# A change to a kernel

A Trainium2 kernel in raw Bass. Each change is traced through the code before it is run; then its result is given, and at the end why.

## The inputs

The reference program's inputs, by name, type and shape:

~~~text
x: float32 [8, 256, 256]
ctx_1024: float32 [8, 256, 256]
mask_BxS2_if1: int32 [8, 256]
mask_Bx1xS2_ik0: int32 [8, 1, 256]
g_xattn: float32 [4]
g_ffn: float32 [4]
L0_xattn_Wq: float32 [256, 256]
L0_xattn_Wk: float32 [256, 256]
L0_xattn_Wv: float32 [256, 256]
L0_xattn_Wcq: float32 [256, 256]
L0_xattn_Wck: float32 [256, 256]
L0_xattn_Wcv: float32 [256, 256]
L0_xattn_gamma: float32 [256]
L0_xattn_beta: float32 [256]
L0_xattn_W1: float32 [256, 256]
L0_xattn_b1: float32 [256]
L0_ffn_router_W: float32 [256, 15]
L0_ffn_router_b: float32 [15]
L0_ffn_sW1: float32 [256, 256]
L0_ffn_sb1: float32 [256]
L0_ffn_sW2: float32 [256, 256]
L0_ffn_sb2: float32 [256]
L0_ffn_eW1: float32 [15, 256, 256]
L0_ffn_eb1: float32 [15, 256]
L0_ffn_eW2: float32 [15, 256, 256]
L0_ffn_eb2: float32 [15, 256]
L1_xattn_Wq: float32 [256, 256]
L1_xattn_bq: float32 [256]
L1_xattn_Wk: float32 [256, 256]
L1_xattn_bk: float32 [256]
L1_xattn_Wv: float32 [256, 256]
L1_xattn_bv: float32 [256]
L1_xattn_Wo: float32 [256, 256]
L1_xattn_bo: float32 [256]
L1_ffn_gate_w: float32 [8, 256]
L1_ffn_expert_gate: float32 [8, 704, 256]
L1_ffn_expert_up: float32 [8, 704, 256]
L1_ffn_expert_down: float32 [8, 256, 704]
L1_ffn_shared_gate: float32 [704, 256]
L1_ffn_shared_up: float32 [704, 256]
L1_ffn_shared_down: float32 [256, 704]
L2_xattn_Wq: float32 [256, 256]
L2_xattn_bq: float32 [256]
L2_xattn_Wk: float32 [256, 256]
L2_xattn_bk: float32 [256]
L2_xattn_Wv: float32 [256, 256]
L2_xattn_bv: float32 [256]
L2_xattn_Wo: float32 [256, 256]
L2_xattn_bo: float32 [256]
L2_ffn_ln_gamma: float32 [256]
L2_ffn_ln_beta: float32 [256]
L2_ffn_Wr: float32 [8, 256]
L2_ffn_W12: float32 [8, 2048, 256]
L2_ffn_W3: float32 [8, 256, 1024]
L3_xattn_ln_gamma: float32 [256]
L3_xattn_ln_beta: float32 [256]
L3_xattn_w_q: float32 [256, 1024]
L3_xattn_w_kv: float32 [256, 2048]
L3_xattn_w_out: float32 [1024, 256]
L3_xattn_b_out: float32 [256]
L3_xattn_gate: float32 [1]
L3_ffn_shared_up: float32 [1, 256, 1024]
L3_ffn_shared_down: float32 [1, 1024, 256]
L3_ffn_routed_up: float32 [8, 256, 1024]
L3_ffn_routed_down: float32 [8, 1024, 256]
L3_ffn_router_w: float32 [256, 8]
~~~

## The kernel

This version passes the check below. Parts that the changes do not touch are left out, as marked.

~~~python
from contextlib import ExitStack
import numpy as np
import concourse.bass as bass
from concourse import mybir
from concourse.alu_op_type import AluOpType as ALU
F32 = mybir.dt.float32
F32R = mybir.dt.float32r
BF16 = mybir.dt.bfloat16
I32 = mybir.dt.int32
ACT = mybir.ActivationFunctionType
AX = mybir.AxisListType
P = 128
B = 8
S = 256
D = 256
N = B * S
T = N // P
KC = D // P
# ... lines 19 to 74 left out
    def sb(self, name, shape, dt=F32):
        return self.ctx.enter_context(self.nc.sbuf_tensor(f"{self.name}_{name}", shape, dt))
# ... lines 77 to 81 left out
def moe_phase(nc, G, name, layer, E, K, FC, glu, func, shared, w_dram, rw_dram, rb_dram=None,
# ... lines 83 to 86 left out
    JT = 4 if FC == 2 else 2
# ... lines 88 to 97 left out
    NS = max(FC, 8) if JT == 4 else FC
# ... lines 99 to 102 left out
    per_slot = CI // NS
    assert CI % NS == 0 and ROWS <= XROWS
# ... lines 105 to 107 left out
    with ExitStack() as ctx:
        A = Alloc(nc, ctx, name)
        sb, ps, sem = A.sb, A.ps, A.sem
# ... lines 111 to 115 left out
        with ExitStack() as c2:
# ... lines 117 to 147 left out
            with nc.Block() as block:
# ... lines 149 to 163 left out
                def _(act):
# ... lines 165 to 191 left out
                    act.activation(ex[:, :, :], t1[:, :, :], ACT.Exp).then_inc(exped, 1)
# ... lines 193 to 202 left out
                def _(pe):
# ... lines 204 to 234 left out
                    for s in range(T - 1, 0, -1):
                        pe.matmul(rank[:, s:T, :], G["ones_bf"][:, :], Mb[:, 0:T - s, :], start=(s == T - 1), stop=False,
                                  skip_group_check=True)
                    pe.matmul(rank[:, :, :], G["before_bf"][:, :], Mb[:, :, :], start=False, stop=True, skip_group_check=True)
                    for t in range(T):
                        mm = pe.matmul(cntp, G["ones_bf"][:, :], Mb[:, t, :], start=(t == 0), stop=(t == T - 1), skip_group_check=True)
                    mm.then_inc(rank_ready, 1)
                @block.vector
                def _(v):
                    def bc_e(a):
                        return a[:, :].rearrange("p (t o) -> p t o", o=1).broadcast_to([P, T, E])
                    def stats_of(g, src, done):
                        r8 = slice(8 * g, 8 * g + 8)
# ... lines 248 to 369 left out
        with ExitStack() as c2:
            M = Alloc(nc, c2, name + "m")
            raw = [M.sb(f"raw{s}", [P, CW]) for s in range(NS)]
            whi = [M.sb(f"whi{s}", [P, WW], F32R) for s in range(NS)]
            wlo = [M.sb(f"wlo{s}", [P, WW], F32R) for s in range(NS)]
            b12 = [M.sb(f"b12_{s}", [P, 1 + P]) for s in range(NS)] if biases else None
# ... lines 376 to 386 left out
            w_in = [M.sem(f"w_in{s}") for s in range(NS)]
# ... lines 388 to 400 left out
            def jobs_of(t):
                return list(enumerate(jobs))[t * per_tile:(t + 1) * per_tile]
# ... lines 403 to 420 left out
            def split_lo(e, i, lo, hi, c):
                s = c % NS
                wait(e, b_ok if biases else w_hi, i, lo, CI, c + 1)
                wait(e, h_used, i, lo, CI, c - NS + 1)
                e.tensor_tensor(wlo[s][:, :], raw[s][:, 0:WW], whi[s][:, :].bitcast(F32), ALU.subtract).then_inc(
                    w_lo_v if in_shared(i, lo, hi, c // FC) else w_lo_p, 1)
            with nc.Block() as block:
                @block.sync
                def _(sp):
                    def load_w(i, lo, hi, c, expert):
                        s = c % NS
                        src = w_dram[expert, c % FC] if isinstance(expert, int) else \
                            w_dram[bass.ds(expert, 1), c % FC].rearrange("o p w -> (o p) w")
                        sem, a, b = of_lo(i, lo, hi, c - NS)
# ... lines 435 to 451 left out
                    first = [expert_of(0, 0, 0, j) for j in range((NS - 1) // FC + 1)]
                    for c in range(NS):
# ... lines 454 to 461 left out
                    def body(i, lo, hi):
                        known = {}
                        for c in range(CI):
# ... lines 465 to 472 left out
                            if is_job(lo, hi, (c + NS) // FC):
                                tj = (c + NS) // FC
                                if tj not in known:
                                    known[tj] = expert_of(i, lo, hi, tj)
                                load_w(i, lo, hi, c + NS, known[tj])
# ... lines 478 to 527 left out
                def _(act):
                    def split_hi(i, lo, hi, c):
                        s = c % NS
                        wait(act, w_in[s], i, lo, 16 * per_slot, 16 * (c // NS + 1))
                        wait(act, h_used, i, lo, CI, c - NS + 1)
# ... lines 533 to 547 left out
                    def body(i, lo, hi):
                        for c in range(CI):
# ... lines 550 to 556 left out
                            else:
                                wait(act, h_ready, i, lo, CI, c - RG + 1)
                                if biases:
                                    wait(act, b_ok, i, lo, CI, c + 1)
                                    act.activation(h_f[c % RG][:, :], gu[c % RG][:, 0:BS], func, bias=b12[c % NS][:, 0:1]).then_inc(act_done, 1)
# ... lines 562 to 572 left out
                    for n, (src, hi_, lo_) in enumerate(jobs):
# ... lines 574 to 576 left out
                def _(v):
# ... lines 578 to 581 left out
                    def take_b(i, lo, hi, c):
                        s = c % NS
                        wait(v, w_hi, i, lo, CI, c + 1)
                        wait(v, h_used, i, lo, CI, c - NS + 1)
                        v.tensor_copy(b12[s][:, :], raw[s][:, WW:CW]).then_inc(b_ok, 1)
                    def y_bias(i, lo, hi, job):
# ... lines 588 to 590 left out
                        for cj in range(FC):
                            s = (job * FC + cj) % NS
# ... lines 593 to 647 left out
                def _(pe):
# ... lines 649 to 656 left out
                    def first_product(i, lo, hi, c):
                        j, cj = divmod(c, FC)
                        q, s = j % 2, c % NS
# ... lines 660 to 671 left out
                    def second_product(i, lo, hi, c):
                        j, cj = divmod(c, FC)
                        q, s = j % 2, c % NS
# ... lines 675 to 678 left out
                        for t in range(BT):
                            h = (hh[0][c % RG][:, t * P:(t + 1) * P], hh[1][c % RG][:, t * P:(t + 1) * P])
                            mm = mm3(pe, yp[q][:, t * D:(t + 1) * D], h, w, cj == 0 and t == 0, cj == FC - 1 and t == BT - 1,
                                     skip_group_check=True)
# ... lines 683 to 715 left out
def setup_phase(nc, G, I):
    with ExitStack() as ctx:
        A = Alloc(nc, ctx, "set")
        loaded = A.sem("loaded")
        before = A.sb("before", [P, P])
        g8 = A.sb("g8", [P, 8])
        with nc.Block() as block:
            @block.sync
            def _(sp):
                sp.dma_start(G["x"][:, :, :], I["x"].rearrange("b (t p) d -> p (b t) d", p=P)).then_inc(loaded, 16)
                for q, name in enumerate(("g_xattn", "g_ffn")):
# ... lines 727 to 767 left out
def moe_layer(nc, G, I, layer, jobs=()):
# ... lines 769 to 834 left out
def load_split(nc, name, jobs, st_cols, loads=None, vector_first=None, scalar_first=None, pool_work=None):
    with ExitStack() as ctx:
# ... lines 837 to 841 left out
        with nc.Block() as block:
            @block.sync
            def _(sp):
                if loads:
                    loads(sp)
                for n, (src, hi, lo) in enumerate(jobs):
# ... lines 848 to 851 left out
            def _(act):
                if scalar_first:
                    scalar_first(act)
                for n, (src, hi, lo) in enumerate(jobs):
# ... lines 856 to 858 left out
            def _(v):
                if vector_first:
                    vector_first(v)
                for n, (src, hi, lo) in enumerate(jobs):
# ... lines 863 to 868 left out
def head_weights(A, dh, weights):
    HD, OC = 16 * dh, 2 if dh == 16 else 8
# ... lines 871 to 881 left out
def heads_phase(nc, G, I, name, layer, dh, weights, w, mask=None, rotary=False, inner=None, biases=None, gate=None):
    H = 16
# ... lines 884 to 886 left out
    OC = NGR
# ... lines 888 to 890 left out
    if small:
        ROUNDS = [(3, "nT", 0), (4, "q", 0), (5, "k", 0), (8, "v", 0), (9, "qT", 0), (10, "kT", 0), (11, "qT", 1), (12, "kT", 1),
                  (13, "qT", 2), (14, "kT", 2), (15, "qT", 3), (15, "kT", 3)]
        OWN = []
    else:
        ROUNDS = [(4, "nT", 0), (5, "nT", 1), (6, "qT", 0), (7, "kT", 0), (8, "qT", 1), (9, "kT", 1), (10, "V0", 0), (10, "qT", 2),
# ... lines 897 to 902 left out
    with ExitStack() as ctx:
        A = Alloc(nc, ctx, name)
        sb, ps, sem = A.sb, A.ps, A.sem
# ... lines 906 to 999 left out
        if small:
            QT, KT = sb("QT", [P, 8, S], F32R), sb("KT", [P, 8, S], F32R)
# ... lines 1002 to 1005 left out
        else:
            KT = hl("KT", [P, 8, S])
            V = hl("V", [P, TB, HD])
        p_sb = [sb(f"p{q}", [P, TB, S]) for q in range(4)]
        nm, rs, ri = (sb(n, [P, 4, TB]) for n in ("nm", "rs", "ri"))
        pT = [[sb(f"pT{h}{q}", [P, KC, S], F32R) for q in range(4)] for h in ("hi", "lo")]
        OT = hl("OT", [P, OC, S])
        s_ps = [ps(f"s{q}", [P, TB, S]) for q in range(2)]
        t_ps = [ps(f"t{q}", [P, KC, S]) for q in range(2)]
# ... lines 1015 to 1017 left out
        s_ready, m_ready, e_done, r_done, n_done, t_ready, ph_done, pl_done, pv_done, oh_done, ol_done, out_ready, x_done = (
            sem(n) for n in ("s_ready", "m_ready", "e_done", "r_done", "n_done", "t_ready", "ph_done", "pl_done", "pv_done",
# ... lines 1020 to 1026 left out
        def rounds_at(h, last):
            return [(pos, kind, part) for pos, (slot, kind, part) in enumerate(body_rounds(last)) if slot == h]
        def laid_at(h, h_q, h_k, last):
            kind = {h_q: "q", h_k: "k"}.get(h) if small and not last else None
            return [(pos, k, part) for pos, (_, k, part) in enumerate(BODY) if k == kind]
        def done_by(kind, part=0):
# ... lines 1033 to 1049 left out
        with nc.Block() as block:
# ... lines 1051 to 1069 left out
            def _(pe):
                def scores(i, lo, s):
# ... lines 1072 to 1077 left out
                    wait(pe, e_done, i, lo, H, s - 1)
                    if small:
                        b = i + s // H
                        row = mask16[:, b, :, :] if isinstance(b, int) else mask16[:, bass.ds(b, 1), :, :].rearrange("p o t s -> p (o t) s")
                        pe.matmul(s_ps[q][:, :, :], ident16[:, :], row if rotary else row.broadcast_to([P, TB, S]), start=True, stop=False,
                                  skip_group_check=True)
                    for t in range(TB):
                        if small:
                            r = 64 * (h % 2)
                            mm = pe.matmul(s_ps[q][:, t, :], QT[r:r + 64, h // 2, t * P:(t + 1) * P], KT[r:r + 64, h // 2, :], start=False, stop=True,
                                           skip_group_check=True)
# ... lines 1089 to 1091 left out
                def turn_p(i, lo, s):
                    wait(pe, n_done, i, lo, H, s + 1)
                    wait(pe, pl_done, i, lo, H, s - 1)
                    for kc in range(KC):
                        for t in range(TB):
                            mm = pe.transpose(t_ps[s % 2][:, kc, t * P:(t + 1) * P], p_sb[s % 4][:, t, kc * P:(kc + 1) * P], ident[:, :])
                    mm.then_inc(t_ready, 1)
                def values(i, lo, s, last=False):
                    h = s % H
                    g = h // GH
                    if h % GH == 0:
                        wait(pe, ol_done, i, lo, NGR, (s // H) * NGR + g - 1)
                        if g == 1:
                            wait(pe, x_done, i, lo, 1, s // H)
                    wait(pe, pl_done, i, lo, H, s + 1)
                    if small:
                        if h == 0 or h == 8:
                            wait(pe, vh_done, i, lo, 2, 2 * (s // H) + 1 + h // 8)
                        out = o_ps[g % 2][:, 0:S]
                        for kc in range(KC):
                            for e in range(2):
                                mm = pe.matmul(out, vp[:, kc, h // 4, P * (h % 4):P * (h % 4) + P], pT[e][s % 4][:, kc, :], start=(h % GH == 0 and kc == 0 and e == 0),
                                               stop=(h % GH == GH - 1 and kc == KC - 1 and e == 1))
                    else:
                        if h == 0:
                            wait(pe, rd_done, i, lo, NRD, PRO + (s // H - 1) * NRD + done_by("V0", 1))
                        if h == 8:
                            wait(pe, rd_done, i, lo, NRD, PRO + (s // H) * NRD + 1 + [r[1:] for r in body_rounds(last)].index(("V1", 1)))
                        out = o_ps[g % 2][:, (h % 2) * S:(h % 2 + 1) * S]
                        for kc in range(KC):
                            mm = mm3(pe, out, [a[:, kc, (h // 2) * P:(h // 2 + 1) * P] for a in V], [a[s % 4][:, kc, :] for a in pT],
                                     kc == 0, kc == KC - 1)
                    mm.then_inc(pv_done, 1)
                def project(i, lo, nxt):
                    wait(pe, ol_done, i, lo, NGR, (nxt + 1) * NGR)
                    out = o_ps[1][:, :].rearrange("p (t d) -> p t d", t=TB)
                    for t in range(TB):
                        for c in range(OC):
                            mm = mm3(pe, out[:, t, :], [a[:, c, t * P:(t + 1) * P] for a in OT], [a[:, c, :] for a in wo], c == 0, c == OC - 1)
# ... lines 1131 to 1182 left out
                for pos, (_, kind, part) in enumerate(ROUNDS):
# ... lines 1184 to 1186 left out
                def body(i, lo, hi):
                    last = hi == B - 1
                    for h in range(H):
# ... lines 1190 to 1194 left out
                        if not (lo == 0 and h < 2):
                            values(i, lo, h - 2, last)
# ... lines 1197 to 1199 left out
                values(B - 1, B - 1, H - 2, True)
                values(B - 1, B - 1, H - 1, True)
                project(B - 1, B - 1, 0)
            @block.scalar
            def _(act):
                def weights_of(i, lo, s):
# ... lines 1206 to 1208 left out
                    for t in range(TB):
                        ins = act.activation(p_sb[s % 4][:, t, :], src[:, t, :], ACT.Exp, bias=nm[:, s % 4, t:t + 1], scale=-1.0,
                                             accum_out=rs[:, s % 4, t:t + 1])
                    ins.then_inc(e_done, 1)
                def p_hi(i, lo, s):
                    wait(act, t_ready, i, lo, H, s + 1)
                    wait(act, pv_done, i, lo, H, s - 3)
                    act.activation(pT[0][s % 4][:, :, :], t_ps[s % 2][:, :, :], ACT.Copy).then_inc(ph_done, 1)
                def o_hi(i, lo, turn, g):
                    wait(act, pv_done, i, lo, H, turn * H + (g + 1) * GH)
                    if g == 0:
                        wait(act, out_ready, i, lo, 1, turn)
                    if small:
                        ins = act.activation(OT[0][:, g, :], o_ps[g % 2][:, 0:S], ACT.Copy)
                    else:
                        for e in range(2):
                            ins = act.activation(OT[0][64 * e:64 * e + 64, g, :], o_ps[g % 2][64 * e:64 * e + 64, e * S:(e + 1) * S], ACT.Copy)
                    ins.then_inc(oh_done, 1)
                def round_(i, lo, a, pos, kind, part):
# ... lines 1228 to 1260 left out
                    else:
                        half = 512 * (kind == "V1")
                        wait(act, pv_done, i, lo, H, H * batch - H + (16 if half else 8))
                        act.activation(V[0][:, part, half:half + 512], bank[:, :], ACT.Copy).then_inc(rd_hi, 1)
                def v_hi(i, lo, turn, half):
                    wait(act, v_ready, i, lo, 1, turn + 1)
                    wait(act, pv_done, i, lo, H, H * turn - H + 8 * half + 8)
# ... lines 1268 to 1270 left out
                for pos, (_, kind, part) in enumerate(ROUNDS):
# ... lines 1272 to 1296 left out
            def _(v):
                def max_of(i, lo, s):
                    wait(v, e_done, i, lo, H, s - 1)
                    wait(v, s_ready, i, lo, H, s + 1)
                    v.tensor_reduce(nm[:, s % 4, :], s_ps[s % 2][:, :, :], AX.X, ALU.min).then_inc(m_ready, 1)
                def inverse(i, lo, s):
                    wait(v, e_done, i, lo, H, s + 1)
                    v.reciprocal(ri[:, s % 4, :], rs[:, s % 4, :]).then_inc(r_done, 1)
                def p_lo(i, lo, s):
                    wait(v, ph_done, i, lo, H, s + 1)
                    v.tensor_tensor(pT[1][s % 4][:, :, :], t_ps[s % 2][:, :, :], pT[0][s % 4][:, :, :].bitcast(F32), ALU.subtract).then_inc(pl_done, 1)
                def o_lo(i, lo, turn, g):
                    wait(v, oh_done, i, lo, NGR, turn * NGR + g + 1)
                    if small:
                        ins = v.tensor_tensor(OT[1][:, g, :], o_ps[g % 2][:, 0:S], OT[0][:, g, :].bitcast(F32), ALU.subtract)
                    else:
                        for e in range(2):
                            r = slice(64 * e, 64 * e + 64)
                            ins = v.tensor_tensor(OT[1][r, g, :], o_ps[g % 2][r, e * S:(e + 1) * S], OT[0][r, g, :].bitcast(F32), ALU.subtract)
# ... lines 1316 to 1320 left out
                def round_(i, lo, a, pos, kind, part):
# ... lines 1322 to 1345 left out
                    elif kind == "qT":
                        for e in range(2):
                            r = slice(64 * e, 64 * e + 64)
                            heads = slice(4 * part + e, 4 * part + 4, 2)
# ... lines 1350 to 1367 left out
                for pos, (_, kind, part) in enumerate(ROUNDS):
# ... lines 1369 to 1403 left out
            def _(pool):
                def normalize(i, lo, s):
                    wait(pool, r_done, i, lo, H, s + 1)
                    pool.tensor_tensor(p_sb[s % 4][:, :, :], p_sb[s % 4][:, :, :],
                                       ri[:, s % 4, :].rearrange("p (t o) -> p t o", o=1).broadcast_to([P, TB, S]), ALU.mult).then_inc(n_done, 1)
# ... lines 1409 to 1452 left out
                    rotate_sum(0, 0, 0, kind)
                for s in range(LEAD - 1):
                    normalize(0, 0, s)
                def body(i, lo, hi):
                    for h in range(H):
                        if not (hi == B - 1 and h + 2 >= H):
                            normalize(i, lo, h + 2)
                        if h == 0 and hi < B - 1:
                            norm(i, lo, 1)
                        if rotary and h in (4, 6) and hi < B - 1:
                            rotate_products(i, lo, 1, "q" if h == 4 else "k")
                        if rotary and h in (5, 7) and hi < B - 1:
                            rotate_sum(i, lo, 1, "q" if h == 5 else "k")
                        if h == 9 and lo > 0:
                            add_bias(i, lo, -1)
                run_loop(pool, B, CUTS, body)
                add_bias(B - 1, B - 1, 0)
def small_phase(nc, G, I, name, layer, weights, w, mask, biases, rotary):
    H, dh, L = 16, 16, 8
    NS = B * H
    scale = 0.25
    NEG = -1.0e9 if rotary else -BIG
    QB = 384 if rotary else 512
    MC = 3 if rotary else 2
    plan = [(-4, "nT", 0), (-3, "q", 0), (-2, "k", 0), (1, "v", 0), (3, "qT", 0), (5, "kT", 0), (6, "qT", 1), (7, "kT", 1),
            (8, "qT", 2), (10, "kT", 2), (11, "qT", 3), (15, "kT", 3), (13, "mt", 0), (17, "mt", 1), (21, "mt", 2), (25, "mt", 3),
            (26, "OT", 0), (34, "OT", 1), (36, "out", 0)]
    ROUNDS = sorted(((16 * (b - 1) + at, kind, b, part) for b in range(B) for at, kind, part in plan), key=lambda r: r[0])
    POS = {r[1:]: i for i, r in enumerate(ROUNDS)}
    ON_ACT = ("qT", "mt")
    USED = {}
    for r in ROUNDS:
        USED[r[1:]] = 1 + sum((k in ON_ACT) == (r[1] in ON_ACT) for k, _, _ in USED)
    FIRST, LAST = ROUNDS[0][0], ROUNDS[-1][0] + 1
    def rounds_at(s):
        return [r[1:] for r in ROUNDS if r[0] == s]
    def batch_at(s, at):
        b = (s - at) // 16 + 1
        return b if (s - at) % 16 == 0 and 0 <= b < B else None
    with ExitStack() as ctx:
        A = Alloc(nc, ctx, name)
        sb, ps, sem = A.sb, A.ps, A.sem
        hl = lambda n, shape: [sb(f"{n}_{h}", shape, F32R) for h in ("hi", "lo")]
        x, ident, identr = G["x"], G["ident"], G["identr"]
        wq, wk, wv, wo = (w[n] for n in ("q", "k", "v", "o"))
        nmean, rstd = sb("nmean", [P, T]), sb("rstd", [P, T])
        st = {"mv": sb("mv", [P, T, 2]), "tmp": sb("tmp", [P, T])}
        tg, bo, b3 = sb("tg", [P, 1]), sb("bo", [P, D]), sb("b3", [P, 3, D])
        mi = sb("mi", [P, B * TB], I32)
        km = sb("km", [P, B * TB])
        if rotary:
            cs = sb("cs", [P, TB, 3, 8])
            tri_f, tri, ident16 = sb("tri_f", [P, P]), sb("tri", [P, 2, P], BF16), sb("ident16", [P, P], BF16)
            bad, ok16, kq = sb("bad", [P, B, TB]), sb("ok16", [P, B, TB], BF16), sb("kq", [P, B, TB])
            dg, dgc = sb("dg", [P, B, TB, P], BF16), sb("dgc", [P, B, P], BF16)
            ind = sb("ind", [P, B, P])
            r1, r2 = sb("turn1", [P, TB, D]), sb("turn2", [P, TB, D])
        n_sb = sb("n", [P, TB, D])
        nT, cT = hl("nT", [P, KC, S]), hl("cT", [P, KC, S])
        qf, kf = sb("qf", [P, TB, D]), sb("kf", [P, TB, D])
        qs, ks = (sb(n, [P, TB, H, 4, dh], F32R) for n in ("qs", "ks"))
        QT = [sb(f"QT{q}", [P, 2, H // 2, S], F32R) for q in range(2)]
        KT = [sb(f"KT{q}", [P, H // 2, S], F32R) for q in range(2)]
        vp = [sb(f"vp{q}", [P, KC, H, dh + 1]) for q in range(2)]
        p_sb = [sb(f"p{q}", [P, QB]) for q in range(3)]
        mm_sb = [sb(f"mm{q}", [P, 2, 2, TB]) for q in range(2)]
        m3 = sb("m3", [P, 2, 2, MC])
        mT = [sb(f"mT{q}", [8, P], F32R) for q in range(2)]
        ri = sb("ri", [P, 16])
        o_sb = sb("o", [P, TB, D])
        OT = hl("OT", [P, 2, S])
        s_ps = [ps(f"s{q}", [P, 512]) for q in range(2)]
        t_ps = [ps(f"t{q}", [P, 512]) for q in range(2)]
        o_ps = [ps(f"o{q}", [P, 512]) for q in range(2)]
        r_ps = [ps(f"r{q}", [P, 512]) for q in range(2)]
        loaded, c_in, row_in = sem("loaded"), sem("c_in"), sem("row_in")
        stats, masked, counted, kq_done, dg_done, ind_ready, ind_done = (
            sem(n) for n in ("stats", "masked", "counted", "kq_done", "dg_done", "ind_ready", "ind_done"))
        n_ready, aux_done, f_raw, f_ready, laid_hi, laid_lo = (sem(n) for n in ("n_ready", "aux_done", "f_raw", "f_ready", "laid_hi", "laid_lo"))
        tri_ready, cleared, rd_ready, rd_act, rd_dve, nT_hi, OT_hi = (sem(n) for n in ("tri_ready", "cleared", "rd_ready", "rd_act", "rd_dve", "nT_hi", "OT_hi"))
        s_ready, m_done, mq_ready, mt_done, st_ready, e_done, pv_done, on_done, x_done = (
            sem(n) for n in ("s_ready", "m_done", "mq_ready", "mt_done", "st_ready", "e_done", "pv_done", "on_done", "x_done"))
        n_loads = 5 + 2 * rotary
        def bc_t(a):
            return a.rearrange("p (o n) -> p o n", o=1).broadcast_to([P, TB, D])
        def both(bank):
            return bank[:, :].rearrange("p (c s) -> p c s", c=2)
        def done(kind, b, part=0):
            return USED[(kind, b, part)]
        with nc.Block() as block:
            @block.sync
            def _(sp):
# ... lines 1545 to 1559 left out
                for s in range(FIRST, LAST):
# ... lines 1561 to 1570 left out
            def _(pe):
                def scores(s):
                    b, h = divmod(s, H)
                    j = h // 4
                    if h % 4 == 0:
                        pe.wait_ge(rd_act, done("qT", b, j))
                        pe.wait_ge(rd_dve, done("kT", b, j))
                    if s == H:
                        pe.wait_ge(cleared, 2)
                    if s >= 2:
                        pe.wait_ge(m_done, s - 1)
                    bank, q, k = s_ps[s % 2], QT[b % 2], KT[b % 2]
                    if rotary:
                        pe.matmul(bank[:, P:3 * P], ident16[:, :], tri[:, :, :], start=True, stop=False, skip_group_check=True)
                        pe.matmul(bank[:, 0:2 * P], q[:, h % 2, h // 2, 0:P], k[:, h // 2, :], start=False, stop=False, skip_group_check=True)
                        mm = pe.matmul(bank[:, 2 * P:3 * P], q[:, h % 2, h // 2, P:S], k[:, h // 2, 0:P], start=False, stop=True, skip_group_check=True)
                    else:
                        for t in range(TB):
                            mm = pe.matmul(bank[:, t * S:(t + 1) * S], q[:, h % 2, h // 2, t * P:(t + 1) * P], k[:, h // 2, :], start=(t == 0), stop=True,
                                           skip_group_check=True)
                    mm.then_inc(s_ready, 1)
                def shifted(s):
                    b, h = divmod(s, H)
# ... lines 1594 to 1611 stand in the diff
                    g, half = h % 8, s // 8
                    if h == 0:
                        pe.wait_ge(rd_dve, done("v", b))
                    if g == 0 and half >= 2:
                        pe.wait_ge(on_done, half - 1)
                    out = o_ps[half % 2][:, 0:16 * (dh + 1)].rearrange("p (t h c) -> p t h c", t=2, h=8)
                    v = vp[b % 2]
                    if rotary and g == 0:
# ... lines 1620 to 1632 stand in the diff
                def project(bank, src, w_, swap=False):
                    for t in range(TB):
                        at = (1 - t if swap else t) * P
                        for k in range(KC):
                            mm = mm3(pe, bank[:, t * D:(t + 1) * D], [y[:, k, at:at + P] for y in src], [y[:, k, :] for y in w_],
                                     k == 0, k == KC - 1)
                    return mm
                def round_(kind, b, part):
                    pos = POS[(kind, b, part)]
                    bank = r_ps[pos % 2]
                    if pos >= 2:
                        before = ROUNDS[pos - 2][1:]
                        pe.wait_ge(rd_act if before[0] in ON_ACT else rd_dve, USED[before])
                    if kind == "nT":
                        pe.wait_ge(n_ready, b + 1)
                        for k in range(KC):
                            for t in range(TB):
                                mm = pe.transpose(bank[:, k * S + t * P:k * S + (t + 1) * P], n_sb[:, t, k * P:(k + 1) * P], ident[:, :])
                    elif kind == "q":
                        pe.wait_ge(rd_dve, done("nT", b))
                        mm = project(bank, nT, wq)
                    elif kind == "k":
                        pe.wait_ge(c_in, 32 * (b + 1))
# ... lines 1656 to 1661 left out
                            pe.wait_ge(laid_lo, 2 * b + 1 + (kind == "kT"))
                        flat = (qs if kind == "qT" else ks)[:, :, :, :, :].rearrange("p t h g d -> p t (h g d)")
                        for c in range(2):
                            for t in range(TB):
                                at = c * S + (1 - t if kind == "qT" else t) * P
                                mm = pe.transpose(bank[:, at:at + P].bitcast(F32R), flat[:, t, (2 * part + c) * P:(2 * part + c + 1) * P], identr[:, :])
                    elif kind == "mt":
                        n = 4 * b + part
                        pe.wait_ge(mq_ready, n + 1)
                        mm = pe.transpose(bank[0:8, 0:P], mm_sb[n % 2][:, :, :, :].rearrange("p e a t -> p (e a t)"), ident[:, :])
                    elif kind == "OT":
                        pe.wait_ge(on_done, 2 * b + part + 1)
                        for t in range(TB):
                            mm = pe.transpose(bank[:, t * P:(t + 1) * P], o_sb[:, t, part * P:(part + 1) * P], ident[:, :])
                    else:
                        pe.wait_ge(rd_dve, done("OT", b, 1))
                        mm = project(bank, OT, wo, swap=True)
                    mm.then_inc(rd_ready, 1)
                if rotary:
                    pe.wait_ge(masked, 1)
                    cnt = r_ps[0][:, 0:B * TB].rearrange("p (b t) -> p b t", t=TB)
                    pe.matmul(cnt, G["before_bf"][:, :], ok16[:, :, :], start=True, stop=False, skip_group_check=True)
                    pe.matmul(cnt[:, :, 1], G["ones_bf"][:, :], ok16[:, :, 0], start=False, stop=True, skip_group_check=True).then_inc(counted, 1)
                    pe.wait_ge(kq_done, 1)
                    pe.wait_ge(tri_ready, 1)
                pe.wait_ge(cleared, 1)
                for s in range(FIRST, max(LAST, NS + 2)):
                    if rotary and s == -7:
                        pe.wait_ge(dg_done, 1)
                        for q in range(2):
                            pe.matmul(o_ps[q][:, :], G["ones_bf"][:, :], dgc[:, 4 * q:4 * q + 4, :], start=True, stop=True).then_inc(ind_ready, 1)
                    if 0 <= s + L < NS:
                        scores(s + L)
                    if 0 <= s < NS:
                        shifted(s)
                    for r in rounds_at(s):
                        round_(*r)
                    if 0 <= s - 1 < NS:
                        values(s - 1)
# ... lines 1701 to 1710 stand in the diff
                    if b > 0:
                        act.wait_ge(rd_ready, POS[(kind + "T", b - 1, 3)] + 1)
                    src = f[:, :, :].rearrange("p t (h d) -> p (t h) d", d=dh)
                    flat = dst[:, :, :, :, :].rearrange("p t h g d -> p (t h) g d")
                    src = src.rearrange("p n (o d) -> p n o d", o=1).broadcast_to([P, TB * H, 2, dh])
                    act.activation(flat[:, :, 0:2, :] if kind == "q" else flat[:, :, 0:3:2, :], src, ACT.Copy).then_inc(laid_hi, 1)
                def round_(kind, b, part):
                    pos = POS[(kind, b, part)]
                    bank = r_ps[pos % 2]
                    if kind == "nT":
                        act.wait_ge(rd_ready, pos + 1)
                        act.activation(nT[0][:, :, :], both(bank), ACT.Copy).then_inc(nT_hi, 1)
# ... lines 1723 to 1729 stand in the diff
                    elif kind == "mt":
                        n = 4 * b + part
                        act.wait_ge(rd_ready, pos + 1)
                        if n >= 2:
                            act.wait_ge(row_in, 32 * (n - 1))
                        act.activation(mT[n % 2][:, :], bank[0:8, 0:P], ACT.Copy, scale=-1.0)
                        act.drain().then_inc(mt_done, 1)
                        act.drain().then_inc(rd_act, 1)
                    elif kind == "OT":
                        act.wait_ge(rd_ready, pos + 1)
                        act.activation(OT[0][:, part, :], bank[:, 0:S], ACT.Copy).then_inc(OT_hi, 1)
                if rotary:
                    act.wait_ge(loaded, 16 * n_loads)
                    act.activation(tri[:, :, :], tri_f[:, :].rearrange("p (o k) -> p o k", o=1).broadcast_to([P, 2, P]), ACT.Copy, scale=-1.0)
                    act.activation(ident16[:, :], ident[:, :], ACT.Copy)
                    act.drain().then_inc(tri_ready, 1)
                for s in range(FIRST, max(LAST, NS + 2)):
                    if 0 <= s < NS:
                        weights_of(s)
                    if rotary and s == -6:
                        for q in range(2):
                            act.wait_ge(ind_ready, q + 1)
                            act.activation(ind[:, 4 * q:4 * q + 4, :], o_ps[q][:, :].rearrange("p (b k) -> p b k", k=P), ACT.Copy).then_inc(ind_done, 1)
                    for at, kind in ((0, "q"), (2, "k")):
                        if batch_at(s, at) is not None:
                            lay_hi(batch_at(s, at), kind)
                    for r in rounds_at(s):
                        round_(*r)
            @block.vector
            def _(v):
                def largest(s):
                    b, h = divmod(s, H)
                    n, e, a = s // 4, h % 2, h % 4 // 2
                    v.wait_ge(s_ready, s + 1)
                    if h % 4 == (3 if rotary else 0) and n >= 2:
                        v.wait_ge(rd_ready, POS[("mt", (n - 2) // 4, (n - 2) % 4)] + 1)
                    m = m3 if rotary else mm_sb[n % 2]
                    v.tensor_reduce(m[:, e, a, :], s_ps[s % 2][:, 0:QB].rearrange("p (c k) -> p c k", c=MC), AX.X, ALU.max).then_inc(m_done, 1)
                    if h % 4 == 3:
                        if rotary:
                            v.drain()
                            v.tensor_tensor(mm_sb[n % 2][:, :, :, 0], m3[:, :, :, 0], m3[:, :, :, 1], ALU.max)
                            v.tensor_copy(mm_sb[n % 2][:, :, :, 1], m3[:, :, :, 2])
# ... lines 1773 to 1780 left out
                def normalize(half):
                    b, g = divmod(half, 2)
                    v.wait_ge(pv_done, 8 * half + 8)
                    if half >= 2:
                        v.wait_ge(rd_ready, POS[("OT", b - 1, g)] + 1)
                    o = o_ps[half % 2][:, 0:16 * (dh + 1)].rearrange("p (n c) -> p n c", c=dh + 1)
                    v.reciprocal(ri[:, :], o[:, :, dh])
                    v.drain()
                    out = o_sb[:, :, g * P:(g + 1) * P].rearrange("p t (h d) -> p t h d", d=dh)
                    o4 = o_ps[half % 2][:, 0:16 * (dh + 1)].rearrange("p (t h c) -> p t h c", t=2, h=8)
                    r4 = ri[:, :].rearrange("p (t h o) -> p t h o", t=2, o=1).broadcast_to([P, 2, 8, dh])
                    v.tensor_tensor(out, o4[:, :, :, 0:dh], r4, ALU.mult).then_inc(on_done, 1)
                def round_(kind, b, part):
                    pos = POS[(kind, b, part)]
                    bank = r_ps[pos % 2]
                    if kind == "nT":
                        v.wait_ge(nT_hi, b + 1)
                        v.tensor_tensor(nT[1][:, :, :], both(bank), nT[0][:, :, :].bitcast(F32), ALU.subtract).then_inc(rd_dve, 1)
                    elif kind in ("q", "k"):
                        v.wait_ge(rd_ready, pos + 1)
                        f, j = (qf, 0) if kind == "q" else (kf, 1)
                        if b > 0:
                            v.wait_ge(laid_hi, 2 * b - 1 + j)
                        v.scalar_tensor_tensor(f[:, :, :], both(bank), scale if kind == "q" else 1.0, bc_t(b3[:, j, :]), ALU.mult, ALU.add)
                        v.drain().then_inc(rd_dve, 1)
                        v.drain().then_inc(f_raw if rotary else f_ready, 1)
                    elif kind == "v":
                        v.wait_ge(rd_ready, pos + 1)
                        if b >= 2:
                            v.wait_ge(pv_done, 16 * (b - 1))
                        heads = lambda a: a.rearrange("p t (h d) -> p t h d", d=dh)
                        v.tensor_tensor(vp[b % 2][:, :, :, 0:dh], heads(both(bank)), heads(bc_t(b3[:, 2, :])), ALU.add).then_inc(rd_dve, 1)
# ... lines 1813 to 1819 stand in the diff
                        v.tensor_tensor(OT[1][:, part, :], bank[:, 0:S], OT[0][:, part, :].bitcast(F32), ALU.subtract).then_inc(rd_dve, 1)
                    elif kind == "out":
                        v.wait_ge(rd_ready, pos + 1)
                        xb = x[:, TB * b:TB * b + TB, :]
                        v.scalar_tensor_tensor(xb, both(bank), tg[:, 0:1], xb, ALU.mult, ALU.add)
                        v.drain().then_inc(rd_dve, 1)
                        v.drain().then_inc(x_done, 1)
                stats_all(v, None, G["bn"], st, nmean[:, :], rstd[:, :])
                v.drain().then_inc(stats, 1)
                v.wait_ge(loaded, 16 * n_loads)
                v.tensor_copy(tg[:, :], G["tanh_g"][:, layer:layer + 1])
                v.tensor_scalar(km[:, :], mi[:, :], 0.0, NEG, ALU.is_equal, ALU.mult)
                v.tensor_scalar(b3[:, 0, :], b3[:, 0, :], scale, None, ALU.mult)
                if rotary:
                    flat = lambda y: y[:, :, :].rearrange("p b t -> p (b t)")
                    v.tensor_scalar(flat(bad), mi[:, :], 0.0, None, ALU.is_equal)
                    v.drain()
                    v.tensor_scalar(flat(ok16), flat(bad), -1.0, 1.0, ALU.mult, ALU.add)
                    v.drain().then_inc(masked, 1)
                    v.wait_ge(counted, 1)
                    v.tensor_tensor(flat(kq), r_ps[0][:, 0:B * TB], flat(bad), ALU.subtract)
                    v.drain()
                    v.tensor_scalar(flat(kq), flat(kq), 1.0, 0.0, ALU.add, ALU.max)
                    v.drain()
                    v.tensor_scalar(flat(kq), flat(kq), 1.0, None, ALU.min)
                    v.drain()
                v.drain().then_inc(kq_done, 1)
                v.tensor_scalar(bo[:, :], bo[:, :], tg[:, :], None, ALU.mult)
                for s in range(FIRST, max(LAST, NS + 2)):
                    if 0 <= s + L < NS:
                        largest(s + L)
                    if rotary and s == -8:
                        for b in range(B):
                            for t in range(TB):
                                v.tensor_scalar(dg[:, b, t, :], ident[:, :], kq[:, b, t:t + 1], None, ALU.mult)
                        v.drain()
                        for b in range(B):
                            v.tensor_tensor(dgc[:, b, :], ident[:, :], dg[:, b, 0, :], ALU.subtract)
                        v.drain().then_inc(dg_done, 1)
                    for at, kind in ((0, "q"), (2, "k")):
                        if batch_at(s, at) is not None:
                            lay_lo(batch_at(s, at), kind)
                    for r in rounds_at(s):
                        round_(*r)
                    if s >= 9 and (s - 9) % 8 == 0 and (s - 9) // 8 < 2 * B:
                        normalize((s - 9) // 8)
            @block.gpsimd
            def _(pool):
                def norm(b):
                    if b > 0:
                        pool.wait_ge(rd_ready, POS[("nT", b - 1, 0)] + 1)
                    for t in range(TB):
                        at = TB * b + t
                        ins = pool.tensor_scalar(n_sb[:, t, :], x[:, at, :], nmean[:, at:at + 1], rstd[:, at:at + 1], ALU.add, ALU.mult)
                    ins.then_inc(n_ready, 1)
                def aux(b):
                    if b > 0:
                        pool.wait_ge(rd_ready, POS[("kT", b - 1, 3)] + 1)
                    for t in range(TB):
                        cols = lambda y: y[:, TB * b + t:TB * b + t + 1].broadcast_to([P, H])
                        if rotary:
                            pool.tensor_copy(qs[:, t, :, 3, 0], kq[:, b, t:t + 1].broadcast_to([P, H]))
                        pool.tensor_copy(ks[:, t, :, 3, 0], cols(km))
                    pool.drain().then_inc(aux_done, 1)
                def rotate(b, kind):
                    j = ("q", "k").index(kind)
                    f = (qf, kf)[j]
                    pool.wait_ge(f_raw, 2 * b + j + 1)
                    half = lambda y, e: y[:, :, :].rearrange("p t (h e d) -> p t h e d", e=2, d=8)[:, :, :, e, :]
                    tab = lambda q, n: cs[:, :, q, :].rearrange("p t (o d) -> p t o d", o=1).broadcast_to([P, TB, n, 8])
                    pool.tensor_tensor(r1[:, :, :].rearrange("p t (h d) -> p t h d", d=8), f[:, :, :].rearrange("p t (h d) -> p t h d", d=8),
                                       tab(0, 32), ALU.mult)
# ... lines 1892 to 1942 left out
def attention_layer(nc, G, I, layer, w=None):
# ... lines 1944 to 1953 left out
def single_phase(nc, G, I, name, weights, rows):
    NU, NT = 2, 4
# ... lines 1956 to 1966 left out
    with ExitStack() as ctx:
        A = Alloc(nc, ctx, name)
        sb, sem = A.sb, A.sem
# ... lines 1970 to 1980 left out
        n_sb, p_sb, a_sb, h_sb, s_m = (per(n, [P, NT, D]) for n in ("n", "p", "a", "h", "s_m"))
# ... lines 1982 to 2017 left out
        with nc.Block() as block:
# ... lines 2019 to 2034 left out
            def _(pe):
# ... lines 2036 to 2053 left out
                keys = lambda u, t, k: [y[:, k, (t // TB) * S:(t // TB + 1) * S] for y in KT[u]]
# ... lines 2055 to 2059 left out
                for _, k, name in ORDER:
                    u, i = k % 2, k // 2
                    if name in PRODUCTS:
# ... lines 2063 to 2074 left out
                        elif name in ("pT", "cpT"):
                            before(u, i, name, None)
                            pe.wait_ge(e_ready[u], i * 2 + (1 if name == "pT" else 2))
                            mm = turn_rows(i, u, name, p_sb)
# ... lines 2079 to 2084 left out
                        elif name in ("S", "cS"):
                            before(u, i, name, "KT" if name == "S" else "cQT")
                            mm = tokens(i, u, name, QT, keys)
# ... lines 2088 to 2104 left out
            def _(act):
                for _, k, name in ORDER:
# ... lines 2107 to 2113 left out
                    if name in PRODUCTS:
# ... lines 2115 to 2120 left out
                        elif name in ("S", "cS"):
                            act.wait_ge(m_ready[u], i * 2 + (1 if name == "S" else 2))
                            src = s_m[u] if name == "S" else rows4(bank(u, i, name)[:, :, :])
                            for t in range(NT):
                                ins = act.activation(p_sb[u][:, t, :], src[:, t, :], ACT.Exp, bias=nm[u][:, t:t + 1], scale=-1.0,
# ... lines 2126 to 2234 left out
    I = {name[3:]: nc.dram_tensor(name, a.shape, mybir.dt.from_np(a.dtype), kind="ExternalInput").ap()
         for name, a in arrays.items()}
# ... lines 2237 to 2240 left out
~~~

## The check

Each version is built for the chip and then run in the instruction-level simulator with its race detector on. The run must end, and the outputs must be finite and agree with the reference within bounds. A version can fail by a data race, a semaphore race, a deadlock, NaN or inf, wrong values, a read of memory that it has not written, or a refusal by the build. The simulator fills memory that was never written with NaN and refuses most reads of bytes that still belong to an earlier tile. The race detector takes semaphore waits and drains, with what follows from them, as order. Queue order serves between TensorE's matmuls and transposes, except in the row-tile case below; on another engine it does not order a compute instruction's write after an earlier compute instruction's read, whatever the distance. It also counts as data races, when nothing orders them, two engines on one PSUM bank and 32-partition quadrant, reads included; two matmuls from different row tiles of one tiling mode into one bank and quadrant; and two Pool instructions in which different Q7 cores both read or both write the same 16 partitions, the cores being counted from each operand's start partition. A wait on an engine's compute instruction covers its earlier compute instructions. Most reads of SBUF or PSUM bytes last written under another tensor's name are refused, padding included.

## Change 1, to the kernel above

~~~diff
--- before.py
+++ after.py
@@ -1594,18 +1594,19 @@
                     if h % 4 == 0:
                         pe.wait_ge(row_in, 32 * (4 * b + h // 4 + 1))
                     if s >= 2:
-                        pe.wait_ge(e_done, s - 1)
+                        pe.wait_ge(e_done, 2 * s - 2)
                     bank, q, k = t_ps[s % 2], QT[b % 2], KT[b % 2]
                     if rotary:
                         if s == 0:
                             pe.wait_ge(dg_done, 1)
                         pe.matmul(bank[:, P:3 * P], tri[:, 0, :], dg[:, b, :, :], start=True, stop=False, skip_group_check=True)
-                        pe.matmul(bank[:, 0:S], k[:, h // 2, 0:P], q[:, h % 2, h // 2, :], start=False, stop=False, skip_group_check=True)
+                        pe.matmul(bank[:, 0:S], k[:, h // 2, 0:P], q[:, h % 2, h // 2, :], start=False, stop=True,
+                                  skip_group_check=True).then_inc(st_ready, 1)
                         mm = pe.matmul(bank[:, S:S + P], k[:, h // 2, P:S], q[:, h % 2, h // 2, 0:P], start=False, stop=True, skip_group_check=True)
                     else:
-                        for c in range(KC):
-                            mm = pe.matmul(bank[:, c * S:(c + 1) * S], k[:, h // 2, c * P:(c + 1) * P], q[:, h % 2, h // 2, :], start=(c == 0), stop=True,
-                                           skip_group_check=True)
+                        pe.matmul(bank[:, 0:S], k[:, h // 2, 0:P], q[:, h % 2, h // 2, :], start=True, stop=True,
+                                  skip_group_check=True).then_inc(st_ready, 1)
+                        mm = pe.matmul(bank[:, S:2 * S], k[:, h // 2, P:S], q[:, h % 2, h // 2, :], start=False, stop=True, skip_group_check=True)
                     mm.then_inc(st_ready, 1)
                 def values(s):
                     b, h = divmod(s, H)
@@ -1620,13 +1621,14 @@
                         if s == 0:
                             pe.wait_ge(ind_done, 2)
                         pe.matmul(out[:, 1, :, :], ind[:, b, :], v[:, 1, 8 * (h // 8):8 * (h // 8) + 8, :], start=True, stop=False, skip_group_check=True)
-                    pe.wait_ge(e_done, s + 1)
                     p = p_sb[s % 3]
                     if rotary:
                         blocks = [(0, 0, 0), (1, 0, P), (0, 1, 2 * P)]
                     else:
                         blocks = [(t, c, c * S + t * P) for c in range(KC) for t in range(TB)]
                     for i, (t, c, at) in enumerate(blocks):
+                        if i == 0 or c > blocks[i - 1][1]:
+                            pe.wait_ge(e_done, 2 * s + 1 + c)
                         mm = pe.matmul(out[:, t, g, :], p[:, at:at + P], v[:, c, h, :], start=(not rotary and g == 0 and i == 0),
                                        stop=(i == len(blocks) - 1), skip_group_check=True)
                     mm.then_inc(pv_done, 1)
@@ -1701,10 +1703,11 @@
             @block.scalar
             def _(act):
                 def weights_of(s):
-                    act.wait_ge(st_ready, s + 1)
                     if s >= 3:
                         act.wait_ge(pv_done, s - 2)
-                    act.activation(p_sb[s % 3][:, :], t_ps[s % 2][:, 0:QB], ACT.Exp).then_inc(e_done, 1)
+                    for c, keys in enumerate((slice(0, S), slice(S, QB))):
+                        act.wait_ge(st_ready, 2 * s + 1 + c)
+                        act.activation(p_sb[s % 3][:, keys], t_ps[s % 2][:, keys], ACT.Exp).then_inc(e_done, 1)
                 def lay_hi(b, kind):
                     f, dst = (qf, qs) if kind == "q" else (kf, ks)
                     act.wait_ge(f_ready, 2 * b + 1 + (kind == "k"))
@@ -1723,7 +1726,7 @@
                     elif kind == "qT":
                         act.wait_ge(rd_ready, pos + 1)
                         if b >= 2:
-                            act.wait_ge(st_ready, 16 * (b - 2) + 4 * part + 4)
+                            act.wait_ge(st_ready, 32 * (b - 2) + 8 * part + 8)
                         for e in range(2):
                             ins = act.activation(QT[b % 2][64 * e:64 * e + 64, e, 2 * part:2 * part + 2, :], both(bank)[64 * e:64 * e + 64], ACT.Copy)
                         ins.then_inc(rd_act, 1)
@@ -1813,7 +1816,7 @@
                     elif kind == "kT":
                         v.wait_ge(rd_ready, pos + 1)
                         if b >= 2:
-                            v.wait_ge(st_ready, 16 * (b - 2) + 4 * part + 4)
+                            v.wait_ge(st_ready, 32 * (b - 2) + 8 * part + 8)
                         v.tensor_copy(KT[b % 2][:, 2 * part:2 * part + 2, :], both(bank)).then_inc(rd_dve, 1)
                     elif kind == "OT":
                         v.wait_ge(OT_hi, 2 * b + part + 1)
~~~

### Trace

1. The hunks in order.
- Hunk 1, `shifted` on PE: the `e_done` wait becomes `2 * s - 2`. The matmul into `bank[:, 0:S]` now increments `st_ready`, and the last matmul still increments it, so there are two increments per step. The non-rotary loop is unrolled into `bank[:, 0:S]` and `bank[:, S:2 * S]`. It touches `t_ps[s % 2]`, `st_ready`, `e_done`.
- Hunk 2, `values` on PE: the single `e_done` wait is replaced by one wait per key chunk, `2 * s + 1 + c`. It touches `p_sb[s % 3]`, `o_ps`.
- Hunk 3, `weights_of` on ScalarE: one Exp becomes two, over `slice(0, S)` and `slice(S, QB)`. Each waits for `st_ready >= 2 * s + 1 + c` and increments `e_done`. It touches `t_ps[s % 2]`, `p_sb[s % 3]`.
- Hunk 4, ScalarE "qT" round: the `st_ready` target is doubled.
- Hunk 5, VectorE "kT" round: the `st_ready` target is doubled.

2. The shape of the bank. `t_ps = [ps(f"t{q}", [P, 512]) for q in range(2)]`. The body of `ps` is left out. The tensor receives matmul output and is read by Exp as scores, and the passing code writes it with `start=(c == 0)`, relying on one clear of written bits to cover both halves. In fp32, 512 columns are 2048 bytes per partition. The Trainium skill, "PSUM — Partial Sum Buffer", gives a bank as 2 KiB per partition. Eight tensors of this shape (`s`, `t`, `o`, `r`, two each) fill the eight banks exactly. So columns 0:256 and 256:512 of `t_ps[q]` lie in one bank. Both the matmuls and the Exps span all 128 partitions, hence all four quadrants.

3. `st_ready` counts. Step s gives increment 2s+1 on the `0:S` matmul and 2s+2 on the last matmul.
- s = 0: values 1 and 2. s = 1: 3 and 4. s = 60: 121 and 122. s = 127 (NS = 128): 255 and 256.
- All increments come from PE matmuls, which complete in program order, so each target is met by one definite instruction.
- The old target 16(b-2)+4·part+4 counted finished steps; twice that is 32(b-2)+8·part+8. For b = 2, part 0 this is 8, the last matmul of s = 3. For b = 7, part 3 it is 192, the last matmul of s = 95, as the old 96 was. Hunks 4 and 5 keep their meaning.

4. `e_done` counts. Step s gives 2s+1 after the first Exp and 2s+2 after the second.
- `shifted(2)` waits for 2, both Exps of s = 0, before rewriting `t_ps[0]`. `shifted(127)` waits for 252, both Exps of s = 125, bank 1. Reuse of the bank is ordered.
- `values`, rotary: blocks have c = 0, 0, 1. At i = 0 the wait is 2s+1; the blocks read `p[:, 0:128]` and `p[:, 128:256]`, written by the first Exp. At i = 2 the wait is 2s+2; the block reads `p[:, 256:384]`, written by the second Exp.
- `values`, non-rotary: c = 0, 0, 1, 1, with `at` = 0, 128, 256, 384. Waits fall at i = 0 and i = 2, matching the two Exps.
- The overwrite of `p_sb[s % 3]` is still behind `act.wait_ge(pv_done, s - 2)`, which stands before both Exps. These reads and writes are closed by those waits.

5. The first Exp against the last matmul. Does ScalarE read `t_ps[q]` while PE can still write the same bank?
- Non-rotary, s = 0: PE issues the matmul into `bank[:, 0:S]` with `.then_inc(st_ready, 1)`, then `mm = pe.matmul(bank[:, S:2 * S], ...)` with no wait between them.
- ScalarE executes `act.wait_ge(st_ready, 2 * s + 1 + c)` with c = 0, target 1, then reads `t_ps[0][:, 0:256]`.
- Target 1 is met by the first matmul alone. It orders the Exp after that matmul and after earlier PE work, not after the matmul that follows.
- In the other direction, the last matmul has no wait on `e_done` for step s. The only `e_done` wait in `shifted` concerns step s-2 and stands before all the matmuls.
- Rotary, s = 0: the same pair arises, with the last matmul writing `bank[:, S:S + P]`, columns 256:384, while the Exp reads 0:256.
- Could another ScalarE wait order the pair by transitivity? The `pv_done` wait applies from s = 3 and refers to `values(s - 3)`, issued on PE in trip s-2, before `shifted(s)`. ScalarE instructions from earlier trips wait on `rd_ready` of rounds placed at slots up to s-1, which PE issues before `shifted(s)`, and on `st_ready` targets of earlier steps. Waits on `f_ready`, `row_in` and `ind_ready` in trips before s also stem from work that cannot depend on `shifted(s)`, since they would have to pass through PE increments issued after it, and the printed rounds name none.
- At s = 60 the Exp waits for 121 while the matmul that gives 122 writes bank `t_ps[0]`; at s = 127 it is 255 against 256 on `t_ps[1]`.
- The bytes are disjoint, but the PSUM page states that two engines on one bank and quadrant collide even at different columns, and that guarding has to be by bank and quadrant. The check counts this as a data race. The finding: a PE write and a ScalarE read on one bank and quadrant, unordered, in every step and in both branches.

6. The second Exp. It waits for 2s+2, the last matmul, which covers all PE writes of step s to the bank. Its neighbour on ScalarE, the first Exp, reads other columns and writes `p_sb[s % 3][:, 0:256]`, disjoint from `[:, 256:QB]`. No conflict arises between the two.

7. Values and written bits. Non-rotary flags are as before: `start=True` on the first half, `start=False` on the second, which finds its bits cleared and overwrites. Rotary: the mask matmul writes 128:384 with `start=True`; the `0:S` matmul overwrites 0:128 and adds on 128:256; the last adds on 256:384. Only `stop` changed on the middle matmul, and that flag has no effect on the bits. Columns 0:256 are complete at 2s+1, so the first Exp reads finished sums. Operands remain fp32 PSUM in, fp32 SBUF out on ScalarE, with widths 256 and 128 or 256; no space is added.

8. Deadlock. PE in trip s issues `shifted(s)` before `values(s - 1)`, which needs `e_done >= 2s`; ScalarE reaches that after `st_ready >= 2s`, already given in trip s-1, and `pv_done >= s - 3`. Every new target is reached by instructions earlier in the chain, so no cycle is added. Lines 1545 to 1570 and 1773 to 1780 are left out and may hold other waits; they are not judged here.

9. Weighing. The counts of `st_ready` and `e_done` are consistent, values are unchanged, and no cycle appears. The one fault is that of step 5. It depends on no schedule, since no semaphore links the first Exp with the last matmul of `shifted`, and it is present from s = 0 of the first `small_phase` call. The expected result is a data race, reported as a PSUM bank conflict on `t_ps[0]` between the Exp over columns 0:256 and the matmul into the columns from 256.

Verdict before the run: it fails with a data race (chance of passing: 3 in 100).

### Result

The version failed with a data race.

~~~text
PsumBankConflict: PSUM bank conflict (core 0): Activation READ(att1_t0) and the earlier PE WRITE(att1_t0) both use PSUM bank 2, partitions 0-31, and nothing orders them: the earlier instruction is PE instruction #2567 and engine Activation is only synchronized with PE instructions through #2566.
Prior Instruction I-6051 :  PE Matmult out=[dt.float32@att1_t0_set+256:[[512, 128], [1, 128]]] in=[dt.float32r@att1_QT0_set:[[4096, 128], [1, 128]], dt.float32r@att1_KT0_set+128:[[2048, 128], [1, 128]]] start_tensor_calc=False stop_tensor_calc=True tile_size=(128, 128) tile_position=(0, 0)  update:S[att1_st_ready]++1
Current Instruction I-8711 : ACT Activation wait:S[att1_st_ready]>=1 out=[dt.float32@att1_p0_set:[[384, 128], [1, 256]]] in=[dt.float32@att1_t0_set:[[512, 128], [1, 256]], 0, 1, 0] func=ActivationFunctionType.Exp  update:S[att1_e_done]++1
~~~

## Trying a fix

Step 5 found this fault: on `att1_t0`, I-8711 is the first Exp, satisfied by `att1_st_ready` >= 1; I-6051, PE #2567, writes from column 256, while Activation knows PE only through #2566. The repair makes `weights_of` wait for the step's last matmul, keeping two Exps and the per-chunk handoff to `values`.

~~~diff
--- before.py
+++ after.py
@@ -1707,5 +1707,5 @@
                         act.wait_ge(pv_done, s - 2)
                     for c, keys in enumerate((slice(0, S), slice(S, QB))):
-                        act.wait_ge(st_ready, 2 * s + 1 + c)
+                        act.wait_ge(st_ready, 2 * s + 2)
                         act.activation(p_sb[s % 3][:, keys], t_ps[s % 2][:, keys], ACT.Exp).then_inc(e_done, 1)
                 def lay_hi(b, kind):
~~~

Target 2s+2 is given by the step's last matmul, so both Exps follow every PE write of that step to the bank, in both branches. Reuse still waits for `e_done` 2s-2. The first `st_ready` increment stays, so the doubled round targets hold. PE gives 2s+2 without waiting for step s's Exps, so no cycle arises. `values` reads only finished chunks of `p_sb`. The remaining risk is a left-out wait on either semaphore with the old count. Chance of passing: 92 in 100.

The patched version passed the check.

The pass confirms that waiting for the step's last matmul closes the fault; no chip ran it. It is a cure with no needless order, since both halves lie in one bank. It gives up the overlap of the first Exp with the last matmul and keeps the handoff to `values` by chunk. The first `st_ready` increment remains, though no printed wait on `st_ready` has an odd target any more.

## Why change 1 failed

The rule comes from the Trainium skill, "PSUM — Partial Sum Buffer": two engines must be kept apart by bank and 32-partition quadrant, even at disjoint columns. Before the change, the last matmul of each step carried the step's only `st_ready` increment, so the single Exp followed every write of that step to the bank.

A run on a chip can go wrong when the two overlap in time: the page reports a collision error and mostly wrong data for a colliding read (not run).

The trace in hindsight. Step 5 decided it, and it holds: the rotary pair it listed is the pair in the message.

Step 2 rested on the left-out body of `ps`; the message confirms an fp32 row of 512 and names one bank. Step 5's exclusion of an indirect order rested partly on left-out producers of `row_in` and `f_ready`; the message settles it for s = 0. Step 9's "first `small_phase` call" was a guess; the message names only `att1`. No run reported the non-rotary pair. The pass of the patched version agrees with steps 7 and 8 on values and deadlock, but with the first Exp waiting for the last matmul; the order as first changed was not run to its end.

To carry over. When an earlier matmul is given a semaphore increment so that another engine can start reading part of a PSUM tensor, check whether a later matmul writes the same bank and quadrant with nothing ordering it against that read. Disjoint columns of one bank do not separate the two engines.
